# A change to a kernel

A Trainium2 kernel in raw Bass. Each change is traced through the code before it is run; then its result is given, and at the end why.

## The inputs

The reference program's inputs, by name, type and shape:

~~~text
x: float32 [16, 128, 256]
ctx_2048: float32 [16, 128, 256]
mask_BxS2_if1: int32 [16, 128]
L0_attn_W_to_kv: float32 [64, 256]
L0_attn_W_compress: float32 [32, 64]
L0_attn_ln_gamma: float32 [32]
L0_attn_ln_beta: float32 [32]
L0_attn_W_q_comp: float32 [32, 32]
L0_attn_W_kv_comp: float32 [64, 32]
L0_attn_W_comp2lat: float32 [64, 32]
L0_attn_W_out_res: float32 [256, 64]
L0_attn_b_out_res: float32 [256]
L0_xattn_w_q: float32 [256, 256]
L0_xattn_w_k: float32 [64, 256]
L0_xattn_w_v: float32 [64, 256]
L0_xattn_w_o: float32 [256, 256]
L0_xattn_b_o: float32 [256]
L0_ffn_gate_weight: float32 [32, 256]
L0_ffn_gate_up_proj: float32 [32, 192, 256]
L0_ffn_down_proj: float32 [32, 256, 96]
~~~

## The kernel

This version passes the check below. Parts that the changes do not touch are left out, as marked.

~~~python
import itertools
import concourse.bass as bass
from concourse import mybir
from contextlib import ExitStack
NB, P, D = 16, 128, 256
KC = D // P
NE, NI, TOP = 32, 96, 8
SENT = 7
NG, HG, HD = 8, 4, 8
GD = NG * HD
DL, DC = 64, 32
QR = GD // 2
CR = 3 * QR
KR = CR + 1
MR = KR + NG
BIG = 1e30
EPS = 1e-5
KEEP = 0.8
H = 64
VW = 66
VP = P + 16
NTOK = NB * P
SLOTS = NTOK // P
NFULL = NTOK * SENT // P
# ... lines 25 to 31 stand in the diff
NLATE = NBLK - NA
DUMMY = NE * (SLOTS + 1)
REG = SLOTS + 1
ROW = D + NE + TOP + 1
PITCH = 304
NRING = 5
# ... lines 38 to 44 stand in the diff
C1 = 3 * P + 4 * DC + NG
C2 = P + NE + NE + NFULL + SLOTS + NE + 4 + TOP + NB + 1
PERIOD = 18.74
AT = {
    "PE": {"r4": -3.9, "r6": 0.5, "r7": 3.5, "kv": 5.8, "r8": 6.8, "r9": 7.9, "r11": 9.9, "r12": 11.9, "kT": 11.0, "r13": 15.3,
           "wqs": 16, "r15": 18.5, "r16": 20.4, "r17": 23.7, "r17b": 25.7, "mx0": 27.1, "mx1": 27.7, "mx2": 28.4, "mx3": 29.2, "mx4": 30.1, "mx5": 31,
           "c": 32.9, "sm": 34.4, "s0": 34.5, "s1": 35.6, "s2": 36.1, "s3": 36.6, "s4": 36.8, "s5": 37.6, "pv0": 38.9, "pv1": 40.2,
           "vt": 43.5, "oT": 46.6, "wo": 50.8, "xT": 56.9, "lg": 58.0, "rk": 62.9, "la1": 74.5 + (SEEN - 1) * PERIOD,
           "la2": 80 + (SEEN - 1) * PERIOD, "la3": 86.2 + (SEEN - 1) * PERIOD},
    "ACT": {"mk": -7, "r7": 5.7, "kv": 6.3, "r8": 7.3, "r10": 8.2, "r11": 9.3, "r12": 12, "kT": 11.5, "r15": 18.9, "r16": 21.4,
           "r17": 24.6, "r17b": 26.4, "c": 33.8, "s0": 34.9, "s1": 36.4, "s2": 37, "s3": 37.6, "s4": 38.1, "s5": 39.4, "pv1": 41.8,
           "oT": 46.9, "xT": 57.8, "g1": 60.1},
    "DVE": {"r1": -17.3, "mi": -9.85, "r4": -3.1, "r5": -1.5, "r6": 1.1, "r7": 4.8, "mk": 6, "kv": 7.6, "r9": 8.6, "r10": 14.1, "r13": 16.1,
           "wqc": 17, "r16": 22.2, "mx0": 27.9, "mx1": 28.6, "mx2": 29.3, "mx3": 30.2, "mx4": 31, "mx5": 31.5,
            "vt": 43.5, "wo": 51.8, "n3": 55.7, "g1": 58.7, "g2": 60.6, "g3": 61.3, "g4": 61.5, "g5": 61.8, "g6": 62.1,
           "po": 62.9, "g7": 64, "g8": 73.7, "g9": 74.2, "g10": 75.2, "g11": 75.4, "g12": 75.6, "g13": 75.8, "la1": 77.4 + (SEEN - 1) * PERIOD,
           "la2": 83 + (SEEN - 1) * PERIOD, "la3": 86.5 + (SEEN - 1) * PERIOD},
    "POOL": {"r1": -12, "r4": -2.2, "r7": 3.9, "r13": 17.4, "kL": 29.5, "r17": 46.3, "wo": 51.5, "xT": 60, "sc0": 74.6, "sc1": 77.4, "sc2": 80.5,
           "sc3": 82.6, "sc4": 84.5, "sc5": 86.4, "sc6": 87.7},
    "SP": {"ldx": -6.0, "ldc": -2.0, "n3": 42.5, **{f"w{n}": 25.0 + 12.0 * n for n in range(10)}}}
ONCE = {"mi", "mk", "wqs", "wqc", "la1", "la2", "la3"} | {f"w{n}" for n in range(10)}
PAIR0, PAIR = 47.1, 3.2
SOON = {"g7": (0, -1.2, 0), **{f"g{n}": (-6, -10.6, -12.5) for n in range(8, 14)}, **{f"sc{k}": (-5, -9.26 + 1.1 * k - (0, 2.8, 5.9, 8, 9.9, 11.8, 13.1)[k], -11 + 1.1 * k - (0, 2.8, 5.9, 8, 9.9, 11.8, 13.1)[k]) for k in range(SENT)}}
END = {
    "PE": {"oT": 46.9, "wo": 50.1, "xT": 53.3, "lg": 56.5, "rk": 59.7},
    "ACT": {"oT": 47.3, "xT": 53.6, "g1": 57},
    "DVE": {"wo": 50.6, "n3": 52.2, "g1": 56.9, "g2": 57.9, "g3": 58, "g4": 58.1, "g5": 58.2, "po": 60.3, "g6": 61, "g7": 61.1},
    "POOL": {"r17": 28.5, "wo": 51.3}}
PAIRS = {
    "PE": {"T0": 41.5, "T1": 41.6, "G0": 45.2, **{f"P{q}": PAIR0 + PAIR * q for q in range(EARLY)}, "cn": 59.8, "pk": 63},
    "ACT": {"xt0": 42, "xt1": 42.1, "th0": 46.6, **{f"P{q}": PAIR0 + 0.4 + PAIR * q for q in range(EARLY)}},
    "DVE": {**{f"me{q}": PAIR0 - 2.7 + PAIR * q for q in range(EARLY + 1)}, "me0": 44.2, **{f"ab{q}": PAIR0 - 0.3 + PAIR * q for q in range(EARLY + 1)}, "ab0": 47,
            "cn": 60.5, "pl": 63.8},
    "POOL": {"st0": 56, "st1": 57.5, "st2": 59, "st3": 60.5, "st4": 65.2},
    "SP": {}}
def when(engine, step, at, b):
    if b == NB - 1 and step in END.get(engine, {}):
        at = END[engine][step]
    elif b >= SEEN and step in SOON:
        at += SOON[step][b - SEEN]
    return at + PERIOD * b
ORDER = {e: [(s, b) for _, s, b in sorted([(when(e, s, at, b), s, b) for s, at in steps.items() for b in range(NB) if s not in ONCE or b == 0]
                                          + [(at + PERIOD * (NB - 1), s, 0) for s, at in PAIRS[e].items()])] for e, steps in AT.items()}
ENDING = [(s, NB - 1) for s in ("oT", "wo", "xT", "lg", "rk")]
READ = {"kv": ("klo", 1), "kT": ("KA", 1), **{f"mx{u}": ("rmax", u + 1) for u in range(6)}, "c": ("Q3c", 2),
        **{f"s{i}": ("e", i + 1) for i in range(6)}, "vt": ("on", 1),
        "oT": ("oT2_sb", 1), "wo": ("x2", 1), "xT": ("xT_sb", 1), "lg": ("eall", 1), "rk": ("pt", 1),
# ... lines 92 to 94 left out
def decoder_kernel(nc, x, xT, ctxT, maskT, wgu, wd, gateT, wtokv, wcompT, woutresT, wc2l, wqkv, gb, bout, bo,
# ... lines 96 to 98 left out
    with ExitStack() as ctx:
# ... lines 100 to 108 left out
        parts = nc.dram_tensor("parts", (NTOK * SENT, D), f32, kind="Internal").ap()
# ... lines 110 to 141 left out
        x2 = sb("x2", [P, NB, D])
        ctx_all = sb("ctx_all", [P, 2 * D])
        ctx_sb = [ctx_all[:, p * D:(p + 1) * D].rearrange("p (k n) -> p k n", k=KC) for p in range(2)]
        mcol = sb("mcol", [P, NB], i32)
        padcol = sb("padcol", [P, NB])
# ... lines 147 to 159 left out
        Q2 = [Q2_all[:, p * 2 * HG * P:(p + 1) * 2 * HG * P].rearrange("p (f a h n) -> p f a h n", f=2, a=2, h=HG) for p in range(2)]
        kN = two("kN", [P, 2, MR + 1], f32r)
        kN3 = [k[:, :, 0:CR].rearrange("p f (t c) -> p f t c", t=3) for k in kN]
        KA_all = sb("KA", [P, 2 * NG * P], f32r)
        KA = [KA_all[:, p * NG * P:(p + 1) * NG * P].rearrange("p (g m) -> p g m", g=NG) for p in range(2)]
        va, vaL = two("va", [P, 2 * VP]), two("vaL", [P, 2 * VP])
        va_g = [v[:, :].rearrange("p (n w) -> p n w", n=2)[:, :, 0:P].rearrange("p n (k c) -> p n k c", c=32) for v in va]
        vaL_g = [v[:, :].rearrange("p (n w) -> p n w", n=2)[:, :, 0:P].rearrange("p n (i k c) -> p n i k c", k=2, c=32) for v in vaL]
        NM = sb("NM", [P, 4, 32])
        PT = sb("PT", [P, NG, HG, P])
        KL = sb("KL", [P, NG * H], f32r)
        VC = sb("VC", [P, 2, HG, P])
        rdx = two("rdx", [P, NG * HG])
        rowb = two("rowb", [P, PITCH])
        nlmax = [one(), one()]
        ev, mr1, mr2 = two("ev", [P, NE + TOP]), sb("mr1", [P, NE + TOP]), sb("mr2", [P, NE + TOP])
        e8, e7, kept, out8, e8k = (sb(n, [P, TOP]) for n in ("e8", "e7", "kept", "out8", "e8k"))
        tot, rtot, ksum, rk = (one() for _ in range(4))
        cum = [sb(f"cum{n}", [P, 2 * TOP]) for n in range(4)]
        M16, Msum = two("M16", [P, NE], bf16), two("Msum", [P, NE], bf16)
        ce0, pt = sb("ce0", [P, NE]), sb("pt", [P, NE])
        idx = two("idx", [P, TOP], i32)
        stack, seen4 = sb("stack", [P, 5 * NE], bf16), sb("seen4", [P, 4 * NE], bf16)
        cc, jnk = sb("cc", [P, 3]), con[:, P:P + 5 * SLOTS].rearrange("p (n s) -> p n s", n=5)
        ge, oh = con[:, P + 5 * SLOTS:P + 5 * SLOTS + NLATE], sb("oh", [P, NLATE])
        begun, old, whole, low, nmine, excl, incl, v2, vr, taken = (one() for _ in range(10))
        NPICK = 2 * NLATE
        pick, pickp = sb("pick", [P, NPICK]), sb("pickp", [P, NE])
        found = pool_a[:, 8 * PITCH:8 * PITCH + NPICK]
        tbl_i = sb("tbl_i", [P, 2 * NBLK + NE], i32)
        tbl_f, mine = sb("tbl_f", [P, NBLK]), sb("mine", [P, NBLK])
        pad = sb("pad", [P, PITCH])
        xblk = [u.rearrange("p (j d) -> p j d", j=2) for u in [pool_a[:, n * 2 * PITCH:(n + 1) * 2 * PITCH] for n in range(4)]
                + [u[:, :, :, :].rearrange("p a t c -> p (a t c)")[:, 0:2 * PITCH].bitcast(f32) for u in qN]]
        flat, room = PT[:, :, :, :].rearrange("p s h n -> p (s h n)"), iter(range(0, 4096, 2 * NI))
        def shared(n):
            return [flat[:, at:at + n] for at in (next(room) for _ in range(2))]
        dst_all = sb("dst_all", [P, 2 * NDST], i32)
        kjnk, ksl, dst = con[:, 3 * P - 4 * TOP:3 * P].rearrange("p (n k) -> p n k", n=4), two("ksl", [P, 2]), [dst_all[:, 2 * n:2 * n + 2] for n in range(NDST)]
        wjnk, wsl = con[:, 3 * P:3 * P + 4 * NE].rearrange("p (a e) -> p a e", a=4), two("wsl", [P, 2])
        th, av, hv = ([u.rearrange("p (j n) -> p j n", j=2) for u in shared(2 * NI)] for _ in range(3))
        xTb = [flat[:, at:at + 2 * D].rearrange("p (j d) -> p j d", j=2) for at in (1536, 2048)]
        yb = [flat[:, at:at + 2 * D].rearrange("p (j d) -> p j d", j=2) for at in (2560, 3072, 3584)] + [wq_sb[:, :, :], ctx_all[:, :].rearrange("p (j d) -> p j d", j=2), sb("yb5", [P, 2, D])[:, :, :]]
        hTb = [VC[0:NI, n, 0:2, :] for n in range(2)]
        spent = wgu_sb[:, :, :, :].rearrange("p k e n -> p (k e n)")
        NFIN = 5
        fin = [pool_a[:, 18 * D - SENT * D:]] + [u[:, 0:SENT * D].bitcast(f32) for u in (KA_all, Q2_all)] + [spent[:, n * SENT * D:(n + 1) * SENT * D] for n in range(2)]
# ... lines 207 to 213 stand in the diff
        END_PS = bank[7][:, :]
        def ring_bank(use, b):
            if (use, b) in ENDING:
                return END_PS
            return RING[TURN[use, b] % NRING]
        PER = dict(Q2=2, Q3c=2, qT=2, mx=6, rmax=6, s=6, e=6, pv=2, cu=4, gu=2, keep=2, mr1=2, e8=2, fsum=4)
        names = ("wsum w_tok w_first w_kv w_small w_more wgu wd setup_v setup_g setup_p folded zw "
                 "cen mv1 xeps c mvc rsc chat chatT chT qkv rc rsn qk v_sb qkT qkT_sb "
                 "ss smax p rden pT pT_sb oT oT_sb o1 x1 mv2 rs2 x1b x1nT x1nT_sb q qh ql qT Q2 "
                 "kv klo va vl kl kT KA pc tokrow pad padded "
                 "mx rmax cT Q3c s e pv vc vt rdx on oT2 oT2_sb wo x2 ve mv3 rs3 x2n "
                 "xT xT_sb lg nlmax eall e8 mr1 M16 rtot cu keep e8k mr2 ce0 rk ce rnk pt p8 idx ms "
                 "tab snap grp cums pick lists "
                 "XT xtc gu th av bv hT hts Y yc w k dst fsum fadd").split()
        S = {n: ctx.enter_context(nc.semaphore("s_" + n)) for n in names}
        def several(name, n):
            S[name] = [ctx.enter_context(nc.semaphore(f"s_{name}{k}")) for k in range(n)]
        for name, n in (("rest", 2), ("x_in", 2), ("xT_in", 2), ("ctx_in", 2), ("sc", 2), ("bl", FEED), ("pr", FEED), ("fin", NFIN), ("out", 4)):
            several(name, n)
        def nth(name, b, k=1):
            return b * PER.get(name, 1) + k
        def landed(b, n=1):
            return 16 * n * (b // 2 + 1)
        def pads(eng, experts):
            for n in experts:
                row = eng.value_load(tbl_i[0:1, 2 * NBLK + n:2 * NBLK + n + 1], min_val=0, max_val=NE * REG * P - P)
                eng.dma_start(rows[bass.ds(row, P), :], pad[:, :]).then_inc(S["padded"], 16)
        def stored(eng, q):
            eng.wait_ge(S["pr"][q % FEED], 32 * (q // FEED) + 16 * BLOCKS[q])
        block = ctx.enter_context(nc.Block())
        def schedule(engine, steps):
            for step, b in ORDER[engine]:
                steps[step](b)
        @block.sync
        def _(sp):
            def small(name, *loads):
                for dst, src in loads:
                    sp.dma_start(dst, src).then_inc(S[name], 16)
            def ldx_both(b):
                sp.dma_start(xin[b % 2][:, :], x[b]).then_inc(S["x_in"][b % 2], 16)
                sp.dma_start(xinT[b % 2].rearrange("p (k n) -> p k n", k=KC), xT[b]).then_inc(S["xT_in"][b % 2], 16)
            def ldx(b):
                if b >= 2:
                    sp.wait_ge(S["x1"], nth("x1", b - 2))
                if b != 1:
                    ldx_both(b)
                if b == 0:
                    small("w_first", (con[:, :], con1))
                    small("w_small", (l_outres, woutresT), (l_c2l, wc2l), (gb_sb[:, :], gb))
                    sp.wait_ge(S["zw"], 2)
                    small("w_small", (wqkv_sb[0:DC, :], wqkv), (wback[DC:DC + 1, :], bout))
            def ldc(b):
                if b >= 2:
                    sp.wait_ge(S["kv"], nth("kv", b - 2))
                sp.dma_start(ctx_sb[b % 2][:, :, :], ctxT[b]).then_inc(S["ctx_in"][b % 2], 16)
                if b == 0:
                    small("w_kv", (wkv_sb[:, :, :], wkv))
                    ldx_both(1)
                    small("w_kv", (mcol[:, :], maskT))
                    small("w_more", (wq_sb[:, :, :], wq), (wo_sb[:, :, :], wo), (gate_sb[:, :, :], gateT))
                    small("w_more", (bo_sb[:, :], bo))
                    small("w_more", (cob[:, :], con2))
            def w(n):
                def f(_):
                    if n < 8:
                        k, e = n // 4, n % 4 * 8
                        small("wgu", (wgu_sb[:, k, e:e + 8, :], wgu[:, k, e:e + 8, :]))
                    else:
                        e = (n - 8) * 16
                        small("wd", (wd_sb[:, e:e + 16, :], wd[:, e:e + 16, :]))
                return f
            def n3(b):
                if b == 1:
                    sp.wait_ge(S["pad"], 2)
                    sp.dma_start(rows[NE * REG * P:, :], pad[:, :]).then_inc(S["padded"], 16)
            def store(b):
                sp.wait_ge(S["fadd"], nth("fadd", b))
                sp.dma_start(out[b], total[b % 4]).then_inc(S["out"][b % 4], 16)
            schedule("SP", {"ldx": ldx, "ldc": ldc, "n3": n3, **{f"w{n}": w(n) for n in range(10)}})
            sp.wait_ge(S["lists"], 1)
            for p in range(2):
                sp.wait_ge(S["sc"][p], 16 * SENT * ((SEEN + 1 - p) // 2))
            sp.wait_ge(S["x1b"], NB)
            sp.wait_ge(S["x1nT"], NB)
            kept = []
            for q in range(NPAIR):
                if 2 * q == NA:
                    sp.wait_ge(S["lists"], 4)
                    sp.wait_ge(S["padded"], 16 * (NE + 1))
                    for p in range(2):
                        sp.wait_ge(S["sc"][p], 16 * SENT * NB // 2)
                blk = [sp.value_load(tbl_i[0:1, at:at + 1], min_val=0, max_val=NE * REG) for at in range(NBLK + 2 * q, NBLK + 2 * q + BLOCKS[q])]
                if q == 4:
                    sp.wait_ge(S["qT"], nth("qT", NB - 1, 2))
                if q >= FEED:
                    sp.wait_ge(S["XT"], nth("XT", q - FEED))
                    sp.wait_ge(S["w"], nth("w", q - FEED))
                    sp.wait_ge(S["dst"], nth("dst", q - FEED))
                for j in range(BLOCKS[q]):
                    sp.dma_start(xblk[q % FEED][:, j, 0:ROW], rows[bass.ds(blk[j] * P, P), 0:ROW]).then_inc(S["bl"][q % FEED], 16)
                if q == min(PADS_SP):
                    sp.wait_ge(S["lists"], 3)
                pads(sp, PADS_SP.get(q, ()))
# ... lines 317 to 322 stand in the diff
            for n in range(4):
                sp.wait_ge(S["out"][n], 16 * NB // 4)
        @block.gpsimd
        def _(pool):
            gp = nc.gpsimd
            gp.memset(pad[:, :], 0.0).then_inc(S["pad"], 1)
            gp.memset(wqkv_sb[:, :], 0.0).then_inc(S["zw"], 1)
            gp.memset(wback[:, :], 0.0).then_inc(S["zw"], 1)
            gp.memset(half[:, :], -0.5).then_inc(S["setup_g"], 1)
            gp.memset(eps[:, :], EPS).then_inc(S["setup_g"], 1)
            for p in range(2):
                gp.memset(chT[p][:, :], 0.0).then_inc(S["setup_g"], 1)
                gp.memset(v_sb[p][:, DC:], 1.0).then_inc(S["setup_g"], 1)
            for p in range(2):
                gp.memset(qkT[p][:, :, :], 0.0).then_inc(S["setup_g"], 1)
                gp.memset(oT_sb[p][:, :], 0.0).then_inc(S["setup_g"], 1)
            gp.memset(NM[:, :, :], 1.0).then_inc(S["setup_g"], 1)
            pool.wait_ge(S["setup_g"], 2)
            pool.wait_ge(S["mv1"], 1)
            gp.tensor_scalar(xeps[0][:, :], mv["ln1"][0][:, 1:2], EPS, EPS, ALU.add, ALU.mult).then_inc(S["xeps"], 1)
            for p in range(2):
                gp.memset(va[p][:, :], 0.0).then_inc(S["setup_g"], 1)
                gp.memset(vaL[p][:, :], 0.0).then_inc(S["vl"], 1)
                pool.wait_ge(S["vl"], 3 * p + 1)
                for k in range(2):
                    gp.memset(vaL_g[p][k * H:k * H + H, :, :, k, HD:HD + 1], 1.0).then_inc(S["vl"], 1)
                    pool.wait_ge(S["vl"], 3 * p + 2 + k)
                pool.wait_ge(S["setup_g"], 12 + 4 * p)
                gp.memset(va_g[p][:, :, :, HD:HD + 1], 1.0).then_inc(S["setup_g"], 1)
                gp.memset(ev[p][:, NE:], -5.0).then_inc(S["setup_g"], 1)
                gp.memset(rowb[p][:, ROW:], 0.0).then_inc(S["setup_g"], 1)
            gp.memset(e7[:, SENT:], -5.0).then_inc(S["setup_g"], 1)
            gp.memset(stack[:, 0:NE], 0.0).then_inc(S["setup_g"], 1)
            for c in cum:
                gp.memset(c[:, 0:TOP], 0.0).then_inc(S["setup_g"], 1)
            gp.memset(ones[:, :], 1.0).then_inc(S["setup_g"], 1)
            gp.memset(ones16[:, :], 1.0).then_inc(S["setup_g"], 1)
            gp.memset(Msum[1][:, :], 0.0).then_inc(S["setup_g"], 1)
            steps_done = itertools.count(1)
            def inv_std(ln, sm, sr, b, floor=None):
                pool.wait_ge(S[sm], nth(sm, b))
                gp.tensor_tensor(veps[ln][b % 2][:, :], mv[ln][b % 2][:, 1:2], (floor or eps)[:, :], ALU.add).then_inc(S["ve"], 1)
                pool.wait_ge(S["ve"], next(steps_done))
                gp.tensor_tensor(rstd[ln][b % 2][:, :], veps[ln][b % 2][:, :], half[:, :], ALU.pow).then_inc(S[sr], 1)
            def r1(b):
                if b > 0:
                    pool.wait_ge(S["mv1"], nth("mv1", b))
# ... lines 370 to 391 left out
            def xT(b):
                if b == 0:
                    pool.wait_ge(S["w_more"], 5 * 16)
                if b >= 2:
                    pool.wait_ge(S["sc"][b % 2], landed(b - 2, SENT))
                if b == 0:
                    gp.tensor_copy(pad[:, ROW - 1:ROW], tok8[:, NB:NB + 1]).then_inc(S["pad"], 1)
# ... lines 399 to 409 left out
            def scatter(q):
                pool.wait_ge(S["yc"], nth("yc", q))
                pool.wait_ge(S["dst"], nth("dst", q))
                for j in range(BLOCKS[q]):
                    gp.indirect_dma_start(out=parts, out_offset=bass.IndirectOffsetOnAxis(ap=dst[q % NDST][:, j:j + 1], axis=0),
                                          in_=yb[q % FEED][:, j, :], in_offset=None, bounds_check=NTOK * SENT - 1, oob_is_err=False).then_inc(S["pr"][q % FEED], 16)
            schedule("POOL", {"kL": kL, "r1": r1, "r4": r4, "r7": r7, "r13": r13, "r17": r17, "wo": wo_, "xT": xT, **{f"sc{k}": sc(k) for k in range(SENT)},
# ... lines 417 to 420 left out
        def _(act):
# ... lines 422 to 499 left out
                    last.then_inc(S["Q3c"], 1)
            def s_(i):
                def f(b):
                    act.wait_ge(S["s"], nth("s", b, i + 1))
                    if b > 0 and i % 3 == 0:
                        act.wait_ge(S["pv"], nth("pv", b - 1, i // 3 + 1))
                    ac.activation(PT[:, i, :, :].rearrange("p h n -> p (h n)"), ring_bank(f"s{i}", b)[:, :], ACT.Exp,
                                  scale=float(HD) ** -0.5).then_inc(S["e"], 1)
                return f
            def pv(b):
                act.wait_ge(S["pv"], nth("pv", b, 2))
                if b >= 2:
                    act.wait_ge(S["vt"], nth("vt", b - 2))
                copy(VC[:, b % 2, :, :].rearrange("p h n -> p (h n)"), V_PS[:, :]).then_inc(S["vc"], 1)
            def oT_(b):
                act.wait_ge(S["oT2"], nth("oT2", b))
                copy(oT2[b % 2][:, :], ring_bank("oT", b)[:, 0:D]).then_inc(S["oT2_sb"], 1)
            def xT(b):
                act.wait_ge(S["xT"], nth("xT", b))
                copy(xTs[b % 2][:, :], ring_bank("xT", b)[:, 0:D]).then_inc(S["xT_sb"], 1)
            def g1(b):
                if b == 0:
                    act.wait_ge(S["setup_g"], 19)
                act.wait_ge(S["nlmax"], nth("nlmax", b))
                ac.activation(ev[b % 2][:, 0:NE], ring_bank("lg", b)[:, 0:NE], ACT.Exp, bias=nlmax[b % 2][:, :]).then_inc(S["eall"], 1)
            def xt(q):
                act.wait_ge(S["XT"], nth("XT", q))
                if q >= 2:
                    act.wait_ge(S["gu"], nth("gu", q - 2, 2))
                copy(xTb[q % 2][:, 0:BLOCKS[q], :], XT_PS[q % 2][:, 0:BLOCKS[q] * D].rearrange("p (j d) -> p j d", d=D)).then_inc(S["xtc"], 1)
            def tanh(q):
                act.wait_ge(S["gu"], nth("gu", q, BLOCKS[q]))
                if q >= 2:
                    act.wait_ge(S["av"], nth("av", q - 2))
                ac.activation(th[q % 2][:, 0:BLOCKS[q], :], GU_PS[q % 2][:, 0:4 * NI].rearrange("p (j n) -> p j n", j=2)[:, 0:BLOCKS[q], 0:NI], ACT.Tanh, scale=0.5).then_inc(S["th"], 1)
            def hts(q):
                act.wait_ge(S["hT"], nth("hT", q))
                if q >= 2:
                    act.wait_ge(S["Y"], nth("Y", q - 2))
                copy(hTb[q % 2][:, 0:BLOCKS[q], :], HT_PS[q][0:NI, 0:BLOCKS[q] * P].rearrange("p (j n) -> p j n", n=P)).then_inc(S["hts"], 1)
            def yc(q):
                act.wait_ge(S["Y"], nth("Y", q))
                if q >= FEED:
                    stored(act, q - FEED)
                copy(yb[q % FEED][:, 0:BLOCKS[q], :], Y_PS[q % 2][:, 0:BLOCKS[q] * D].rearrange("p (j d) -> p j d", d=D)).then_inc(S["yc"], 1)
            def fetch(b):
                epoch = sum(last < b for last in EPOCH)
# ... lines 547 to 562 stand in the diff
                hts(q)
                if q + 1 < NPAIR:
                    tanh(q + 1)
                if q == min(PADS_ACT):
                    act.wait_ge(S["lists"], 3)
                pads(act, PADS_ACT.get(q, ()))
                yc(q)
                if q in FETCH:
                    fetch(FETCH[q])
            schedule("ACT", {"xt0": lambda _: xt(0), "xt1": lambda _: xt(1), "th0": lambda _: tanh(0), **{f"P{q}": lambda _, q=q: pair(q) for q in range(EARLY)},
                      "mk": mk, "r7": r7, "r8": r8, "r10": r10, "r11": r11, "r12": r12, "r15": r15, "r16": r16, "r17": q_rows(0), "r17b": q_rows(1),
                      "kv": kv, "kT": kT, "c": c, **{f"s{i}": s_(i) for i in range(6)}, "pv1": pv,
# ... lines 575 to 582 stand in the diff
            def stats(ln, src, sm, b):
                v.bn_stats(st[ln][b % 2][:, :], src)
                dve.drain()
                v.bn_aggr(mv[ln][b % 2][:, :], st[ln][b % 2][:, :]).then_inc(S[sm], 1)
            def normal(ln, o, src, b):
                return v.tensor_scalar(o, src, mv[ln][b % 2][:, 0:1], rstd[ln][b % 2][:, :], ALU.subtract, ALU.mult)
            dve.wait_ge(S["w_tok"], 2 * 16)
            v.reduce_sum(l_sum, l_tokv, AX).then_inc(S["cen"], 1)
            dve.wait_ge(S["cen"], 1)
            v.scalar_tensor_tensor(l_cent, l_sum.to_broadcast([DL, D]), -1.0 / D, l_tokv, ALU.mult, ALU.add).then_inc(S["cen"], 1)
            def mi(_):
                dve.wait_ge(S["w_small"], 5 * 16)
                v.tensor_tensor(l_outres, l_outres, l_tokv, ALU.add).then_inc(S["setup_v"], 1)
                dve.wait_ge(S["w_first"], 16)
                v.tensor_scalar(nident[:, :], ident, -BIG, None, ALU.mult).then_inc(S["setup_v"], 1)
                v.tensor_copy(identr[:, :], ident).then_inc(S["setup_v"], 1)
                v.tensor_copy(causalr[:, :], causal).then_inc(S["setup_v"], 1)
                v.tensor_copy(causTr[:, :], causalT)
                for p in range(2):
                    v.tensor_scalar(kN[p][:, :, KR:MR], ident[:, 0:2 * NG].rearrange("p (f g) -> p f g", f=2), 0.0, 1.0, ALU.mult, ALU.add)
                v.tensor_copy(causHr[0:H, :], causal[0:H, 0:H])
                v.tensor_copy(causHr[H:P, :], causal[H:P, H:P])
                v.tensor_copy(causLr[0:H, :], causalT[0:H, 0:H])
                v.tensor_copy(causLr[H:P, :], causalT[H:P, H:P]).then_inc(S["setup_v"], 1)
            def mk(_):
                dve.wait_ge(S["w_kv"], 2 * 16)
                v.tensor_scalar(padcol[:, :], mcol[:, :], 0.0, -BIG, ALU.is_equal, ALU.mult).then_inc(S["pc"], 1)
            def r1(b):
                dve.wait_ge(S["x_in"][b % 2], landed(b))
                stats("ln1", xin[b % 2][:, :], "mv1", b)
            def r4(b):
                dve.wait_ge(S["c"], nth("c", b))
                stats("lnc", R_PS[b % 2][:, 0:DC], "mvc", b)
            def r5(b):
                dve.wait_ge(S["rsc"], nth("rsc", b))
                normal("lnc", chat[b % 2][:, :], R_PS[b % 2][:, 0:DC], b).then_inc(S["chat"], 1)
            def r6(b):
                if b == 0:
                    dve.wait_ge(S["setup_g"], 6)
                dve.wait_ge(S["chatT"], nth("chatT", b))
                v.tensor_scalar(chT[b % 2][0:DC, :], R_PS[b % 2][0:DC, 0:P], gb_sb[:, 0:1], gb_sb[:, 1:2], ALU.mult, ALU.add).then_inc(S["chT"], 1)
            def r7(b):
                dve.wait_ge(S["qkv"], nth("qkv", b))
                v.tensor_tensor(rope_c[b % 2][:, :], R_PS[b % 2][:, 0:2 * DC], cos, ALU.mult).then_inc(S["rc"], 1)
                v.tensor_tensor(rope_s[b % 2][:, :], R_PS[b % 2][:, 2 * DC:4 * DC], sin, ALU.mult).then_inc(S["rsn"], 1)
            def r9(b):
                dve.wait_ge(S["ss"], nth("ss", b))
# ... lines 630 to 684 left out
            def n3(b):
                dve.wait_ge(S["rs3"], nth("rs3", b))
                if b >= 2:
                    dve.wait_ge(S["sc"][b % 2], landed(b - 2, SENT))
# ... lines 689 to 696 left out
            def g2(b):
# ... lines 698 to 702 left out
                v.tensor_copy(e7[:, 0:SENT], e8[:, 0:SENT]).then_inc(S["e8"], 1)
# ... lines 704 to 712 left out
            def g5(b):
# ... lines 714 to 719 left out
                if b in EPOCH or b + 1 == SEEN:
# ... lines 721 to 724 left out
                    else:
                        g = EPOCH.index(b)
# ... lines 727 to 733 left out
            def g9(b):
                dve.wait_ge(S["cu"], nth("cu", b, 4))
                v.scalar_tensor_tensor(kept[:, :], cum[3][:, TOP - 1:2 * TOP - 1], KEEP, e8[:, :], ALU.is_lt, ALU.mult,
                                       accum_out=ksum[:, :]).then_inc(S["keep"], 1)
                v.tensor_scalar(out8[:, :], cum[3][:, TOP - 1:2 * TOP - 1], KEEP, -5.0, ALU.is_ge, ALU.mult).then_inc(S["keep"], 1)
            def g10(b):
                dve.wait_ge(S["keep"], nth("keep", b, 2))
                v.tensor_tensor(e8k[:, :], out8[:, :], kept[:, :], ALU.add).then_inc(S["e8k"], 1)
# ... lines 742 to 752 left out
            def po(b):
                dve.wait_ge(S["rnk"], nth("rnk", b))
                if b == NB - 1:
# ... lines 756 to 800 left out
            def late_read(q):
# ... lines 802 to 805 left out
                elif q == LATE[1]:
                    dve.wait_ge(S["tab"], 7)
                    dve.wait_ge(S["hts"], nth("hts", q))
                    v.tensor_copy(found[:, :], HT_PS[q][:, 2 * P:2 * P + NPICK]).then_inc(S["cums"], 1)
            def late_list(q):
                if q == LATE[0]:
                    dve.wait_ge(S["cums"], 6)
                    dve.wait_ge(S["grp"], 13)
                    v.tensor_tensor(incl[:, :], excl[:, :], nmine[:, :], ALU.add).then_inc(S["cums"], 1)
                    v.scalar_tensor_tensor(v2[:, :], low[:, :], eblk, excl[:, :], ALU.add, ALU.subtract).then_inc(S["cums"], 1)
                    chosen(NLATE)
                    dve.wait_ge(S["cums"], 9)
                    v.scalar_tensor_tensor(oh[:, :], iota_i[:, 0:NLATE], incl[:, :], ge[:, :], ALU.is_lt, ALU.mult).then_inc(S["cums"], 1)
                    dve.wait_ge(S["cums"], 10)
                    picked(NLATE)
                elif q == LATE[1]:
                    dve.wait_ge(S["cums"], 11)
                    listed(NA, NLATE, found)
            def meta(q):
                if q == 0:
                    dve.wait_ge(S["lists"], 2)
                dve.wait_ge(S["bl"][q % FEED], 32 * (q // FEED) + 16 * BLOCKS[q])
                if 2 * q == NA:
                    dve.wait_ge(S["lists"], 5)
                if q >= 2:
                    dve.wait_ge(S["bv"], nth("bv", q - 2))
                for j in range(BLOCKS[q]):
                    i = 2 * q + j
                    last = v.scalar_tensor_tensor(wjnk[:, 2 * (q % 2) + j, :], iota_e, tbl_f[:, i:i + 1], xblk[q % FEED][:, j, D:D + NE], ALU.is_equal, ALU.mult,
                                                  accum_out=wsl[q % 2][:, j:j + 1])
                last.then_inc(S["w"], 1)
                for j in range(BLOCKS[q]):
                    i = 2 * q + j
                    last = v.scalar_tensor_tensor(kjnk[:, 2 * (q % 2) + j, :], xblk[q % FEED][:, j, D + NE:D + NE + TOP], mine[:, i:i + 1], iota_k, ALU.is_equal, ALU.mult,
                                                  accum_out=ksl[q % 2][:, j:j + 1])
                last.then_inc(S["k"], 1)
                dve.wait_ge(S["k"], nth("k", q))
                if q >= NDST:
                    stored(dve, q - NDST)
                v.tensor_tensor(dst[q % NDST][:, 0:BLOCKS[q]], ksl[q % 2][:, 0:BLOCKS[q]], xblk[q % FEED][:, 0:BLOCKS[q], ROW - 1], ALU.add).then_inc(S["dst"], 1)
            def ab(q):
                halves = GU_PS[q % 2][:, 0:4 * NI].rearrange("p (j n) -> p j n", j=2)
                dve.wait_ge(S["th"], nth("th", q))
                v.scalar_tensor_tensor(av[q % 2][:, 0:BLOCKS[q], :], th[q % 2][:, 0:BLOCKS[q], :], 1.0, halves[:, 0:BLOCKS[q], 0:NI], ALU.add, ALU.mult).then_inc(S["av"], 1)
                dve.wait_ge(S["av"], nth("av", q))
                dve.wait_ge(S["w"], nth("w", q))
                if q >= 2:
                    dve.wait_ge(S["hT"], nth("hT", q - 2))
                for j in range(BLOCKS[q]):
                    last = v.scalar_tensor_tensor(hv[q % 2][:, j, :], av[q % 2][:, j, :], wsl[q % 2][:, j:j + 1], halves[:, j, NI:2 * NI], ALU.mult, ALU.mult)
# ... lines 856 to 862 stand in the diff
            def other_sums(b):
                f = fin[place(b)]
                if b >= 4:
                    dve.wait_ge(S["out"][b % 4], 16 * (b // 4))
                dve.wait_ge(S["fsum"], nth("fsum", b, 2))
                v.tensor_tensor(total[b % 4], two_rows[:, 0:D], two_rows[:, D:], ALU.add).then_inc(S["fsum"], 1)
                dve.wait_ge(S["fsum"], nth("fsum", b, 3))
                v.tensor_tensor(total[b % 4], total[b % 4], f[:, 6 * D:], ALU.add).then_inc(S["fsum"], 1)
                dve.wait_ge(S["fsum"], nth("fsum", b, 4))
                v.tensor_tensor(total[b % 4], total[b % 4], x2[:, b, :], ALU.add).then_inc(S["fadd"], 1)
            def cn(_):
                dve.wait_ge(S["tab"], 4)
                v.tensor_scalar(cc[:, 0:2], END_PS[:, 64:66], float(P - 1), None, ALU.add).then_inc(S["grp"], 1)
                dve.wait_ge(S["grp"], 8)
                v.tensor_tensor(vr[:, :], cc[:, 0:1], erow, ALU.add).then_inc(S["grp"], 1)
                blocks_up_to(begun, 3, 0)
                blocks_up_to(old, 4, 1)
                dve.wait_ge(S["grp"], 11)
                v.tensor_scalar(pickp[:, :], diag, vr[:, :], None, ALU.mult).then_inc(S["pick"], 1)
                v.scalar_tensor_tensor(nmine[:, :], begun[:, :], old[:, :], taken[:, :], ALU.subtract, ALU.subtract).then_inc(S["grp"], 1)
                v.tensor_tensor(low[:, :], old[:, :], taken[:, :], ALU.add).then_inc(S["grp"], 1)
            def pl(_):
                dve.wait_ge(S["tab"], 5)
                v.tensor_copy(tbl_i[:, 2 * NBLK:], END_PS[:, 96:96 + NE]).then_inc(S["lists"], 1)
            schedule("DVE", {"la1": la1, "la2": la2, "la3": la3, "mi": mi, "mk": mk, "r1": r1, "r4": r4, "r5": r5, "r6": r6, "r7": r7, "r9": r9, "r10": r10, "r13": r13, "wqc": wq_centred, "r16": r16,
                      "kv": kv, **{f"mx{u}": mx(u) for u in range(6)}, "vt": on, "wo": wo_, "n3": n3,
                      "g1": g1, "g2": g2, "g3": g3, "g4": g4, "g5": g5, **{f"g{6 + n}": sums(n) for n in range(3)}, "g9": g9, "g10": g10, "g11": g11,
# ... lines 890 to 896 stand in the diff
                v.tensor_tensor(two_rows[:, 0:D], two_rows[:, 0:D], two_rows[:, D:], ALU.add).then_inc(S["fsum"], 1)
                dve.wait_ge(S["fsum"], so_far + 2)
# ... lines 899 to 905 stand in the diff
                dve.wait_ge(S["fsum"], so_far + 5)
                v.tensor_tensor(total[b % 4], total[b % 4], f[:, 6 * D:], ALU.add).then_inc(S["fadd"], 1)
            summed = []
            for q in range(EARLY, NPAIR):
                if EARLY < q + 1 < NPAIR:
                    meta(q + 1)
                late_read(q)
# ... lines 913 to 929 stand in the diff
            pe.wait_ge(S["cen"], 2)
            for k in range(KC):
                last = t.matmul(V_PS[:, k * DC:(k + 1) * DC], l_cent[:, k * P:(k + 1) * P], l_comp, start=True, stop=True)
            last.then_inc(S["setup_p"], 1)
            def halves(o, src):
                for k in range(KC):
                    last = t.transpose(o[:, k * P:(k + 1) * P], src[:, k * P:(k + 1) * P], ident)
                return last
            def product(o, xT, w):
                for k in range(KC):
                    last = t.matmul(o, xT[:, k * P:(k + 1) * P], w[:, k, :], start=k == 0, stop=k == KC - 1)
                return last
            def ring(use, b):
                if (use, b) in ENDING:
                    if use == "oT":
                        vacated(4)
                    return END_PS
                n = TURN[use, b]
                if n >= NRING:
                    step, of = USES[n - NRING]
                    name, k = READ[step]
                    pe.wait_ge(S[name], nth(name, of, k))
                return RING[n % NRING]
            def r4(b):
                if b == 0:
                    pe.wait_ge(S["folded"], 1)
                elif b >= 2:
                    pe.wait_ge(S["Q2"], nth("Q2", b - 2, 2))
                pe.wait_ge(S["xT_in"][b % 2], landed(b))
                product(R_PS[b % 2][:, 0:DC], xinT[b % 2], wc).then_inc(S["c"], 1)
                if b == 0:
                    pe.wait_ge(S["setup_v"], 5)
                    t.matmul(V_PS[0:DC, 0:D], l_c2l, l_outres, start=True, stop=True).then_inc(S["setup_p"], 1)
            def r6(b):
                if b == 0:
                    pe.wait_ge(S["w_first"], 16)
                pe.wait_ge(S["chat"], nth("chat", b))
                t.transpose(R_PS[b % 2][0:DC, 0:P], chat[b % 2][:, :], ident).then_inc(S["chatT"], 1)
            def r7(b):
                if b == 0:
                    pe.wait_ge(S["w_small"], 5 * 16)
                pe.wait_ge(S["chT"], nth("chT", b))
                t.matmul(R_PS[b % 2][:, 0:5 * DC], chT[b % 2][:, :], wqkv_sb[:, :], start=True, stop=True).then_inc(S["qkv"], 1)
            def r8(b):
                pe.wait_ge(S["qk"], nth("qk", b))
                pe.wait_ge(S["v_sb"], nth("v_sb", b))
                for a in range(2):
# ... lines 977 to 1152 left out
            def T_(q):
                pe.wait_ge(S["bl"][q % FEED], 32 * (q // FEED) + 16 * BLOCKS[q])
                if q >= 2:
                    pe.wait_ge(S["xtc"], nth("xtc", q - 2))
                for j in range(BLOCKS[q]):
                    for k in range(KC):
                        last = t.transpose(XT_PS[q % 2][:, j * D + k * P:j * D + (k + 1) * P], xblk[q % FEED][:, j, k * P:(k + 1) * P], ident)
# ... lines 1160 to 1169 left out
            def late(q):
# ... lines 1171 to 1174 left out
                elif q == LATE[1]:
# ... lines 1176 to 1185 left out
            def gu(q, j):
                i = 2 * q + j
                if j == 0:
# ... lines 1189 to 1191 left out
                    elif q == 0:
                        pe.wait_ge(S["vc"], nth("vc", NB - 1))
# ... lines 1194 to 1199 left out
            def hT_(q):
# ... lines 1201 to 1203 left out
                elif q <= EARLY + 1:
                    pe.wait_ge(S["hts"], nth("hts", q - 1))
                elif q == EARLY + 2:
# ... lines 1207 to 1255 left out
def shape_constants(np):
# ... lines 1257 to 1283 left out
    d[:, at + 4 + TOP:] = (np.arange(NB + 1)[None, :] * P + p[:, None]) * SENT
    return c, d
def kernel(**inputs):
# ... lines 1287 to 1298 left out
    arrays = {
        "x": a["x"],
        "xT": a["x"].transpose(0, 2, 1).reshape(NB, KC, P, P).transpose(0, 2, 1, 3),
        "ctxT": a["ctx_2048"].transpose(0, 2, 1).reshape(NB, KC, P, P).transpose(0, 2, 1, 3),
# ... lines 1303 to 1323 left out
    out = nc.dram_tensor("out_d", (NB, P, D), mb.dt.float32, kind="ExternalOutput").ap()
# ... lines 1325 to 1327 left out
~~~

## The check

Each version is built for the chip and then run in the instruction-level simulator with its race detector on. The run must end, and the outputs must be finite and agree with the reference within bounds. A version can fail by a data race, a semaphore race, a deadlock, NaN or inf, wrong values, a read of memory that it has not written, or a refusal by the build. The simulator fills memory that was never written with NaN and refuses most reads of bytes that still belong to an earlier tile. The race detector takes semaphore waits and drains, with what follows from them, as order. Queue order serves between TensorE's matmuls and transposes, except in the row-tile case below; on another engine it does not order a compute instruction's write after an earlier compute instruction's read, whatever the distance. It also counts as data races, when nothing orders them, two engines on one PSUM bank and 32-partition quadrant, reads included; two matmuls from different row tiles of one tiling mode into one bank and quadrant; and two Pool instructions in which different Q7 cores both read or both write the same 16 partitions, the cores being counted from each operand's start partition. A wait on an engine's compute instruction covers its earlier compute instructions. Most reads of SBUF or PSUM bytes last written under another tensor's name are refused, padding included.

## Change 1, to the kernel above

~~~diff
--- before.py
+++ after.py
@@ -25,7 +25,7 @@
 NBLK = NFULL + NE
 NPAIR = NBLK // 2
 BLOCKS = [2] * (NPAIR - 1) + [1]
-EPOCH = (5, 10, 13, 15)
+EPOCH = (5, 11, 14, 15)
 SEEN = 13
 NA = 56
 EARLY = 5
@@ -38,7 +38,7 @@
 PADS_ACT = {q: (q - 6,) for q in range(6, 21)}
 PADS_SP = {12: (15, 16), **{q: (q + 4,) for q in range(13, 28)}}
 DONE = [(max(NA + NE, SENT * (last + 1) + NE) + 1) // 2 for last in EPOCH]
-FETCH = {**{45 + 2 * b: b for b in range(6)}, **{57 + 2 * b: 6 + b for b in range(5)}, **{67 + 2 * b: 11 + b for b in range(3)}}
+FETCH = {**{45 + 2 * b: b for b in range(6)}, 58: 6, 60: 7, 62: 8, 63: 9, 65: 10, 67: 11}
 LATE = (6, 8)
 FEED = 6
 NDST = 8
@@ -207,7 +207,7 @@
         total = [wo_sb[:, 0, :], wo_sb[:, 1, :]] + [VC[:, n, 2:4, :].rearrange("p h n -> p (h n)") for n in range(2)]
         two_rows = sb("two_rows", [P, 2 * D])[:, :]
         def place(b):
-            return b % 3 if b < NB - 2 else 3 + b - (NB - 2)
+            return b % 3 if b < NB - 1 else 3
         bank = [ctx.enter_context(nc.psum_tensor(f"bank{n}", [P, 512], f32)) for n in range(8)]
         R_PS, V_PS, RING = bank[0:2], bank[2], bank[3:8]
         XT_PS, GU_PS, HT_PS, Y_PS = bank[0:2], bank[2:4], [bank[4 if q <= EARLY or q % 2 == 0 else 7] for q in range(NPAIR)], bank[5:7]
@@ -317,6 +317,15 @@
                 if q - 11 in FETCH:
                     store(FETCH[q - 11])
                     kept.append(FETCH[q - 11])
+            for q in range(DONE[2] - FEED, DONE[2]):
+                stored(sp, q)
+            for b in range(EPOCH[1] + 1, NB - 1):
+                for done in range(b - 2):
+                    if done not in kept:
+                        store(done)
+                        kept.append(done)
+                sp.wait_ge(S["fsum"], nth("fsum", b - 3, 4))
+                sp.dma_start(fin[place(b)], parts[b * P * SENT:(b + 1) * P * SENT, :].rearrange("(p k) d -> p (k d)", k=SENT)).then_inc(S["fin"][place(b)], 16)
             for b in range(NB):
                 if b not in kept:
                     store(b)
@@ -547,16 +556,16 @@
                 if b == 0 or EPOCH[epoch - 1] == b - 1:
                     for q in range(DONE[epoch] - FEED, DONE[epoch]):
                         stored(act, q)
-                if 3 <= b < NB - 2:
+                if 3 <= b < NB - 1:
                     act.wait_ge(S["fsum"], nth("fsum", b - 3, 4))
-                elif b >= NB - 2:
+                elif b == NB - 1:
                     act.wait_ge(S["Y"], nth("Y", NPAIR - 1))
                 part = parts[b * P * SENT:(b + 1) * P * SENT, :].rearrange("(p k) d -> p (k d)", k=SENT)
-                if b < NB - 2:
+                if b < NB - 1:
                     act.dma_start(fin[place(b)], part).then_inc(S["fin"][place(b)], 16)
                 else:
                     act.dma_start(fin[place(b)][:, 0:4 * D], part[:, 0:4 * D]).then_inc(S["fin"][place(b)], 16)
-                    act.dma_start(fin[place(b)][:, 4 * D:], part[:, 4 * D:]).then_inc(S["rest"][b - (NB - 2)], 16)
+                    act.dma_start(fin[place(b)][:, 4 * D:], part[:, 4 * D:]).then_inc(S["rest"][0], 16)
             def pair(q):
                 if q + 2 < NPAIR:
                     xt(q + 2)
@@ -575,8 +584,7 @@
                       "oT": oT_, "xT": xT, "g1": g1})
             for q in range(EARLY, NPAIR):
                 pair(q)
-            for b in range(NB - 2, NB):
-                fetch(b)
+            fetch(NB - 1)
         @block.vector
         def _(dve):
             v = nc.vector
@@ -856,7 +864,7 @@
                 last.then_inc(S["bv"], 1)
             def first_sums(b):
                 f = fin[place(b)]
-                dve.wait_ge(S["fin"][place(b)], 16 * (b // 3 + 1 if b < NB - 2 else 1))
+                dve.wait_ge(S["fin"][place(b)], 16 * (b // 3 + 1))
                 v.tensor_tensor(two_rows, f[:, 0:2 * D], f[:, 2 * D:4 * D], ALU.add).then_inc(S["fsum"], 1)
                 dve.wait_ge(S["fsum"], nth("fsum", b, 1))
                 v.tensor_tensor(two_rows, two_rows, f[:, 4 * D:6 * D], ALU.add).then_inc(S["fsum"], 1)
@@ -890,7 +898,7 @@
                       "g12": g12, "g13": g13, "po": po, "cn": cn, "pl": pl,
                              **{f"me{q}": lambda _, q=q: meta(q) for q in range(EARLY + 1)}, **{f"ab{q}": lambda _, q=q: ab(q) for q in range(EARLY + 1)}})
             def last_sums(b):
-                f, so_far = fin[place(b)], nth("fsum", NB - 2, 5 * (b - (NB - 2)))
+                f, so_far = fin[place(b)], nth("fsum", NB - 1, 0)
                 dve.wait_ge(S["fin"][place(b)], 16)
                 v.tensor_tensor(two_rows, f[:, 0:2 * D], f[:, 2 * D:4 * D], ALU.add).then_inc(S["fsum"], 1)
                 dve.wait_ge(S["fsum"], so_far + 1)
@@ -899,7 +907,7 @@
                 dve.wait_ge(S["out"][b % 4], 16 * (b // 4))
                 v.tensor_tensor(total[b % 4], two_rows[:, 0:D], x2[:, b, :], ALU.add).then_inc(S["fsum"], 1)
                 dve.wait_ge(S["fsum"], so_far + 3)
-                dve.wait_ge(S["rest"][b - (NB - 2)], 16)
+                dve.wait_ge(S["rest"][0], 16)
                 v.tensor_tensor(total[b % 4], total[b % 4], f[:, 4 * D:5 * D], ALU.add).then_inc(S["fsum"], 1)
                 dve.wait_ge(S["fsum"], so_far + 4)
                 v.tensor_tensor(total[b % 4], total[b % 4], f[:, 5 * D:6 * D], ALU.add).then_inc(S["fsum"], 1)
@@ -913,17 +921,16 @@
                 if EARLY < q + 1 < NPAIR:
                     ab(q + 1)
                 late_list(q)
-                if q - 3 in FETCH:
-                    first_sums(FETCH[q - 3])
                 if q - 4 in FETCH:
                     other_sums(FETCH[q - 4])
                     summed.append(FETCH[q - 4])
+                if q - 3 in FETCH:
+                    first_sums(FETCH[q - 3])
             for b in range(NB):
-                if b not in summed and b < NB - 2:
+                if b not in summed and b < NB - 1:
                     first_sums(b)
                     other_sums(b)
-            for b in range(NB - 2, NB):
-                last_sums(b)
+            last_sums(NB - 1)
         @block.tensor
         def _(pe):
             t = nc.tensor
~~~

### Trace

1. Hunks in order.
   - `EPOCH` becomes (5, 11, 14, 15), which moves `DONE` and the g5 snapshots.
   - `FETCH` loses 12 and 13, and 6 to 11 move to pairs 58, 60, 62, 63, 65, 67.
   - `place(b)` is b % 3 up to 14, and 3 for 15.
   - SP gains, after its pair loop, `stored` waits, stores, and fetches of 12 to 14 into `fin`.
   - ACT `fetch` has bound `NB - 1` and `rest[0]`, and only `fetch(NB - 1)` runs at the tail.
   - DVE `first_sums` always waits for `16 * (b // 3 + 1)`. `last_sums` covers b = 15 only, with a new `so_far`. `other_sums` now precedes `first_sums` in a trip, and the tail loop covers 12 to 14.

2. Constants. NFULL = 112, NBLK = 144, NPAIR = 72, NA = 56.
   - `DONE` from `(max(88, 7 * (last + 1) + 32) + 1) // 2`: last 5 gives 44, last 11 gives (116+1)//2 = 58, last 14 gives (137+1)//2 = 69, last 15 gives 72.
   - Batches up to 11 hold 84 full blocks' worth of rows plus at most 32 partial ones, so positions below 116, which are pairs 0 to 57. Batches up to 14 need 137 positions, which are pairs 0 to 68. Both bounds fit.
   - Does SEEN = 13 still fall between the same epochs? The snapshots were at 5, 10, 12, 13, 15 and are now at 5, 11, 12, 14, 15. The SEEN snapshot stays between indices 1 and 2, and there are still four epochs for the 4 × 32 rows. The g5 bodies (721 to 733) and the list code are left out, so the finer waits there cannot be checked. The printed `EPOCH.index(b)` adapts.

3. ACT fetches. Does `fetch(6)` at pair 58 wait for enough scatters?
   - `epoch` = 1 and `EPOCH[0] == 5`, so it waits `stored` for 52 to 57, which touches all six `pr` semaphores.
   - Scatter 57 needs yc 57, and ACT has issued yc(58) by then, so there is no cycle.
   - Batches 7 to 11 have the same epoch and stand behind that wait on one queue.
   - `fetch(15)`: epoch = 3 and EPOCH[2] = 14, so `stored` covers 66 to 71. For 71 the target is 32·11 + 16, matching `BLOCKS[71] = 1`.

4. Buffer reuse on ACT: `act.wait_ge(S["fsum"], nth("fsum", b - 3, 4))`.
   - b = 9 at pair 63 needs fsum 28, which is `other_sums(6)` in DVE trip 58 + 4 = 62.
   - That DVE trip first runs ab(63), which needs th 63. ACT issued it in pair 62.
   - b = 10 at pair 65 needs `other_sums(7)` in trip 64, behind th 65, issued in pair 64.
   - b = 11 at pair 67 needs `other_sums(8)` in trip 66, behind th 67, issued in pair 66.
   - None of the three needs anything ACT issues after the wait.

5. DVE order, since keys 62 and 63 are adjacent. Does `two_rows` get overwritten while a batch is half summed?
   - Trips: first(8) at 65; other(8) and first(9) both at 66; other(9) at 67; first(10) at 68; other(10) at 69; first(11) at 70; other(11) at 71.
   - In trip 66 the swapped lines run `other_sums(8)` before `first_sums(9)`, so fsum increments stay in batch order, four each.
   - The WAR on `two_rows`: the read raises fsum to nth(8, 3), and `other_sums(8)` waits for that value before its next add. So `first_sums(9)` writes after a waited read.
   - All twelve land in `summed`. The tail does 12, 13, 14, reaching 60 = `nth("fsum", 15, 0)`, which is `so_far`.

6. `fin` counts. Place 0 takes 0, 3, 6, 9, 12; place 1 takes 1, 4, 7, 10, 13; place 2 takes 2, 5, 8, 11, 14. The fifth use waits 80 in each, and `b // 3 + 1` = 5 for 12, 13, 14. Place 3 sees only b = 15, with `wait 16` and `rest[0]` at 16.
   - `fin[3]` overlays `wgu_sb`. The wait on Y(71) stands before the DMA, and Y(71) follows the gate and up matmuls on PE, whose matmuls complete in program order.

7. Two queues now increment one `fin` semaphore. Can DVE's wait for b = 9 (64 on `fin[0]`) be met by SP's DMA for 12?
   - SP issues it only after `sp.wait_ge(S["fsum"], nth("fsum", b - 3, 4))` = 40. DVE reaches 40 only after its own wait on 64.
   - The same wait covers the last read of `fin[0]`, `f[:, 6 * D:]`, which carries fsum 40. For 13 and 14 the values are 44 and 48, with the same argument. Both DMAs are ordered, and the later one cannot fill the earlier count.

8. SP's reads of `parts`. It waits `stored` for 63 to 68, residues 3, 4, 5, 0, 1, 2. For 63 the target is 32·10 + 32 = 352, and for 68 it is 384.
   - Could scatter 69 lend counts to 63? yc(69) stands behind `stored(act, 63)`, so scatter 69 starts after 352 is complete. 70 and 71 behave the same way.
   - The Trainium skill's DMA page has only the full increment mean landed data. These waits use full counts.

9. SP stores and `out`. In the loop, key + 11 gives stores 0 to 5 at q = 56 to 66, 6 at 69, 7 at 71.
   - DVE `other_sums(b)` needs store(b − 4): 8 at trip 66 needs store 4 (SP q = 64); 9 at trip 67 needs store 5 (SP 66); 10 at trip 69 needs store 6 (SP 69); 11 at trip 71 needs store 7 (SP 71).
   - SP q = 71 waits for XT, w and dst of 65, all available early. store(6) waits for fadd 7 from trip 62, and store(7) for trip 64. There is no cycle.

10. SP tail by hand.
   - b = 12: `range(10)` stores 8 and 9 (fadd from trips 66 and 67), then fsum 40, then the fetch.
   - b = 13: store 10 (trip 69), fsum 44.
   - b = 14: store 11 (trip 71), fsum 48.
   - DVE `other_sums(12)` wants out[0] ≥ 48, from stores 0, 4, 8; 13 uses store 9, 14 uses store 10, `last_sums(15)` uses store 11. SP issues each without waiting for any sum of batch 12 or later.
   - The stored(68) wait needs yc and dst of 68, which depend on no SP work still pending.
   - The final loop stores 12 to 15, so each `out[n]` reaches 64.

11. Operands and space: the SP DMA is the same DRAM to SBUF shape ACT uses, 1792 fp32 per partition. `KA_all` holds 2048 columns, and the `pool_a` slice starts at 2816, above `xblk` (2432) and `found` (2608). No tensor is added. `fin[4]` and `rest[1]` simply go unused.

12. Weighing. No printed line yields a fault. The riskiest new access is SP's write of `fin[place(b)]`, closed by its wait on `nth("fsum", b - 3, 4)`. Its source is closed by the six `stored` waits. What remains open is the left-out snapshot and list code under the new epochs. The forecast is that the version passes.

Verdict before the run: it passes the check (chance of passing: 86 in 100).

### Result

The version passed the check.

## Why change 1 passed

A near version deadlocked:

~~~text
DeadlockException: Deadlock detected!
simulate(): machine quiescent with 6 timeline(s) still parked — deadlock:
  Core 0: DVE waits for an instruction of its own.
  Core 0: DVE is stuck at I-9376 (TensorTensor, kernel.py:870): s_fsum (Sem219) is 35 and must be >= 37. DVE I-9376 (TensorTensor, kernel.py:870) would add 1, but DVE is stuck at it; 29 more instructions would add to it.
  Core 0: PE is stuck at I-17003 (EventSemaphore, just before kernel.py:1221): s_bv (Sem211) is 68 and must be >= 69. DVE I-9399 (TensorScalarPtr, kernel.py:863) would add 1, but comes 15 instructions after I-9376, where DVE is stuck; 3 more instructions would add to it.
[cut]
~~~

From that version to this one:

~~~diff
--- before.py
+++ after.py
@@ -922,9 +922,9 @@
                     ab(q + 1)
                 late_list(q)
-                if q - 3 in FETCH:
-                    first_sums(FETCH[q - 3])
                 if q - 4 in FETCH:
                     other_sums(FETCH[q - 4])
                     summed.append(FETCH[q - 4])
+                if q - 3 in FETCH:
+                    first_sums(FETCH[q - 3])
             for b in range(NB):
                 if b not in summed and b < NB - 1:
~~~

The place most easily broken is DVE trip 66. The new `FETCH` holds the adjacent keys 62 (batch 8) and 63 (batch 9), so `q - 4` and `q - 3` both hit in one trip. The rule comes from the code: `fsum` is one count, four per batch, and `nth("fsum", b, k)` assumes that batch b begins only after b − 1 has added all four. `two_rows` is likewise a single buffer.

In this version `other_sums(FETCH[q - 4])` stands before `first_sums(FETCH[q - 3])`, so batch 8 ends at 36 before batch 9 starts.

The near version has them reversed. After batches 0 to 7 (32) and `first_sums(8)` in trip 65 (34), the first add of `first_sums(9)` makes 35. It then waits for `nth("fsum", 9, 1)` = 37. The missing two come from `other_sums(8)`, later on the same engine. The message says exactly this: `s_fsum` is 35 and must be >= 37, and DVE waits for an instruction of its own. PE is a follower: `bv` stands at 68 after `ab(67)`, and the 69th comes with `ab(68)` in trip 67.

That first add, which the count of 35 includes, also overwrote `two_rows` while it still held batch 8's partial sum; the hang comes before `other_sums(8)` reads it, so the run shows no effect on values.

The trace in hindsight. Step 5 decided it: it put `other_sums(8)` and `first_sums(9)` both in trip 66 and showed that the swapped order keeps `fsum` and `two_rows` in batch order.

Step 1 is false in "6 to 11 move to pairs 58, 60, 62, 63, 65, 67". Only 6, 7 and 8 move, from 57, 59 and 61; batches 9, 10 and 11 already stood at 63, 65 and 67. Nothing later rests on it.

Step 12 ranked SP's write of `fin` as riskiest, though the near version broke at the order in step 5.

Steps 2 and 12 left the snapshot and list code open because its lines are left out. The pass settles that doubt for the simulator; a chip was not run.

To carry over. When a schedule table is changed so that two batches' halves fall in one loop trip, write out the shared semaphore's count through that trip and check that the earlier batch's remaining increments come before the later batch's first wait on the same engine.
